# A change to a kernel

A Trainium2 kernel in Tile for eight cores. Each change is traced through the code before it is run; then its result is given, and at the end why.

## The inputs

From the reference program:

~~~python
kernel_name = 'mk_macaron_d1_jaxref_r4_72aa84'
~~~

The reference program's inputs, by name, type and shape, before any split over the cores:

~~~text
L0_attn_x: bfloat16 [8, 512, 512]
L0_attn_W_q: bfloat16 [512, 512]
L0_attn_W_k: bfloat16 [512, 128]
L0_attn_W_v: bfloat16 [512, 128]
L0_attn_W_o: bfloat16 [512, 512]
L0_ffn_w_gate: bfloat16 [512, 2048]
L0_ffn_w_up: bfloat16 [512, 2048]
L0_ffn_w_down: bfloat16 [2048, 512]
~~~

## The kernel

This version passes the check below.

~~~python
import numpy as np
import concourse.bass as bass
from concourse import mybir
BF = mybir.dt.bfloat16
F16 = mybir.dt.float16
F32 = mybir.dt.float32
I16 = mybir.dt.int16
U16 = mybir.dt.uint16
Alu = mybir.AluOpType
Act = mybir.ActivationFunctionType
AX = mybir.AxisListType.X
D, S, I = 512, 512, 2048
EPS = 1e-5
def input_shard_spec():
    return {"L0_attn_x": (("core_a", "core_b", "hbm"), None, None)}
def _tables():
    half = 16
    freqs = 1.0 / 10000.0 ** (np.arange(half, dtype=np.float32) / half)
    ang = np.arange(S, dtype=np.float32)[:, None] * freqs[None, :]
    cos, sin = np.cos(ang).astype(np.float32), np.sin(ang).astype(np.float32)
    c = np.zeros((32, S), np.float32)
    s = np.zeros((32, S), np.float32)
    c[0::2], c[1::2] = cos.T, cos.T
    s[0::2], s[1::2] = -sin.T, sin.T
    swap = np.zeros((128, 128), np.float32)
    for i in range(128):
        swap[i, i ^ 1] = 1.0
    r = np.float32(32.0 ** -0.25)
    return np.tile(c, (4, 1)) * r, np.tile(s, (4, 1)) * r, swap, np.eye(128, dtype=np.float32)
def kernel(tc, ins, outs):
    nc = tc.nc
    x_in = ins["L0_attn_x"]
    out = outs[0]
    V, A, G, PE = nc.vector, nc.scalar, nc.gpsimd, nc.tensor
    const = tc.sbuf_pool(name="const", bufs=1)
    work = tc.sbuf_pool(name="work", bufs=2)
    psum = tc.psum_pool(name="psum", bufs=1)
    with const as cp, work as wp, psum as pp, tc.manual_schedule():
        xb = [cp.tile([128, D], BF, name=f"xb{t}") for t in range(4)]
        xr = x_in[0].rearrange("(t p) d -> t p d", p=128)
        ctab, stab, swapm, eye = _tables()
        ident = cp.tile([128, 128], F16, name="ident")
        swp = cp.tile([128, 128], F16, name="swp")
        cos_t = cp.tile([128, S], F16, name="cos_t")
        sin_t = cp.tile([128, S], F16, name="sin_t")
        wg = [cp.tile([128, 4, 512], BF, name=f"wg{b}") for b in range(4)]
        wu = [cp.tile([128, 4, 512], BF, name=f"wu{b}") for b in range(4)]
        wd = [cp.tile([128, 4, 512], BF, name=f"wd{b}") for b in range(4)]
        wq = cp.tile([128, 4, 512], BF, name="wq")
        wk = cp.tile([128, 4, 128], BF, name="wk")
        wv = cp.tile([128, 4, 128], BF, name="wv")
        wo = cp.tile([128, 4, 512], BF, name="wo")
        gr = ins["L0_ffn_w_gate"].rearrange("(k p) i -> p k i", p=128)
        ur = ins["L0_ffn_w_up"].rearrange("(k p) i -> p k i", p=128)
        dr = ins["L0_ffn_w_down"].rearrange("(b p j) h -> b p j h", p=128, j=4)
        def ld_g(e, b):
            e.dma_start(out=wg[b][:], in_=gr[:, :, b * 512:(b + 1) * 512])
        def ld_u(e, b):
            e.dma_start(out=wu[b][:], in_=ur[:, :, b * 512:(b + 1) * 512])
        def ld_d(e, b):
            e.dma_start(out=wd[b][:], in_=dr[b])
        def ld_w(e, dst, name):
            e.dma_start(out=dst[:], in_=ins[name].rearrange("(k p) i -> p k i", p=128))
        sy, sc = nc.sync, nc.scalar
        sy.dma_start(out=xb[0][:], in_=xr[0])
        sc.dma_start(out=xb[1][:], in_=xr[1])
        G.dma_start(out=ident[:], in_=nc.inline_tensor(eye, name="eye_c")[:, :])
        ld_g(sy, 0)
        ld_u(sc, 0)
        sy.dma_start(out=xb[2][:], in_=xr[2])
        sy.dma_start(out=xb[3][:], in_=xr[3])
        ld_g(sy, 1)
        ld_u(sy, 1)
        ld_d(sy, 0)
        ld_g(sy, 2)
        ld_u(sy, 2)
        ld_d(sy, 1)
        ld_g(sy, 3)
        ld_u(sy, 3)
        ld_d(sy, 2)
        ld_d(sy, 3)
        ld_w(sy, wk, "L0_attn_W_k")
        ld_w(sy, wq, "L0_attn_W_q")
        ld_w(sy, wv, "L0_attn_W_v")
        ld_w(sy, wo, "L0_attn_W_o")
        G.dma_start(out=swp[:], in_=nc.inline_tensor(swapm, name="swap_c")[:, :])
        G.dma_start(out=cos_t[:], in_=nc.inline_tensor(ctab, name="cos_c")[:, :])
        G.dma_start(out=sin_t[:], in_=nc.inline_tensor(stab, name="sin_c")[:, :])
        nhalf = cp.tile([128, 1], F32, name="nhalf")
        G.memset(nhalf[:], -0.5)
        warm = cp.tile([128, 1], F32, name="warm")
        A.activation(warm[:], nhalf[:], Act.Silu)
        vv = cp.tile([128, 4, 4, 33], F16, name="vv")
        G.memset(vv[:], 1.0)
        turn = [0]
        def bank(tag="sa"):
            return pp.tile([128, 512], F32, name=tag, tag=tag, bufs=4 if tag == "sa" else 2)
        def bank2():
            turn[0] = (turn[0] + 1) % 3
            tag = "sb" if turn[0] == 0 else "sa"
            return [bank(tag), bank(tag)]
        def acc_tile(i, shape):
            return pp.tile(shape, F32, name=f"acc{i}", tag=f"acc{i}", bufs=1)
        def ln_stats(src):
            st = wp.tile([128, 6], F32, name="bnst", tag="bnst", bufs=3)
            V.bn_stats(st[:], src)
            return src, st
        def ln_rstd(sv):
            src, st = sv
            mv = wp.tile([128, 2], F32, name="bnmv", tag="bnmv", bufs=3)
            rs = wp.tile([128, 2], F32, name="bnrs", tag="bnrs", bufs=3)
            V.bn_aggr(mv[:], st[:])
            V.tensor_scalar(rs[:, 0:1], mv[:, 1:2], EPS, None, Alu.add)
            G.tensor_tensor(rs[:, 1:2], rs[:, 0:1], nhalf[:], Alu.pow)
            return src, mv, rs
        def ln_norm(sv):
            src, mv, rs = sv
            xn = wp.tile([128, D], F16, name="xn", tag="xn", bufs=3)
            V.tensor_scalar(xn[:], src, mv[:, 0:1], rs[:, 1:2], Alu.subtract, Alu.mult)
            return xn
        def ln_a(*srcs):
            sv = [ln_stats(x) for x in srcs]
            sv = [ln_rstd(x) for x in sv]
            return [ln_norm(x) for x in sv]
        def t_tile():
            return pp.tile([128, 4, 128], F16, name="tp", tag="sa", bufs=4)
        def ln_b(xn, dstT, t):
            tp = t_tile()
            for k in range(4):
                PE.transpose(tp[:, k, :], xn[:, k * 128:(k + 1) * 128], ident[:])
            A.copy(dstT[:, :, t * 128:(t + 1) * 128], tp[:])
        class Ffn:
            def __init__(self, xT, c0, n, tanh=False):
                self.xT, self.c0, self.n, self.tanh = xT, c0, n, tanh
                self.s, self.hs = {}, {}
            def mm(self, ps, w, b, j0, js):
                n = self.n
                lw = w[b][:].rearrange("p k (c j) -> p k j c", j=4)
                for j in js:
                    for k in range(4):
                        PE.matmul(ps[:, j * n:(j + 1) * n], lhsT=lw[:, k, j0 + j, :],
                                  rhs=self.xT[:, k, self.c0:self.c0 + n], start=(k == 0), stop=(k == 3))
            def gu(self, b):
                n, J = self.n, 512 // self.n
                s16 = wp.tile([128, 4, n], F16, name="s16", tag="s16", bufs=3)
                u16 = wp.tile([128, 4, n], F16, name="u16", tag="u16", bufs=2)
                for j0 in range(0, 4, J):
                    gp, up = bank2()
                    self.mm(gp, wg, b, j0, range(J))
                    A.activation(s16[:, j0:j0 + J, :], gp[:].rearrange("p (j n) -> p j n", j=J), Act.Silu)
                    self.mm(up, wu, b, j0, range(J))
                    A.copy(u16[:, j0:j0 + J, :], up[:].rearrange("p (j n) -> p j n", j=J))
                self.s[b] = s16, u16
            def gu_steps(self, b):
                n = self.n
                s16 = wp.tile([128, 4, n], F16, name="s16", tag="s16", bufs=3)
                u16 = wp.tile([128, 4, n], F16, name="u16", tag="u16", bufs=2)
                t16 = wp.tile([128, 4, n], F16, name="t16", tag="t16", bufs=1)
                g16 = wp.tile([128, 4, n], F16, name="g16", tag="g16", bufs=1)
                self.s[b] = s16, u16
                gp = bank("sb")
                gv = gp[:].rearrange("p (j n) -> p j n", j=4)
                self.mm(gp, wg, b, 0, (0, 1))
                yield
                self.mm(gp, wg, b, 0, (2, 3))
                A.activation(t16[:], gv, Act.Tanh, scale=0.5)
                A.copy(g16[:], gv)
                G.tensor_tensor(t16[:], t16[:], g16[:], Alu.mult)
                G.tensor_tensor(t16[:], t16[:], g16[:], Alu.add)
                yield
                up = bank("sb")
                self.mm(up, wu, b, 0, (0, 1))
                yield
                self.mm(up, wu, b, 0, (2, 3))
                A.copy(u16[:], up[:].rearrange("p (j n) -> p j n", j=4))
                G.tensor_tensor(s16[:], t16[:], u16[:], Alu.mult)
                yield
            def sp(self, b, hmul=None):
                for _ in self.sp_steps(b, hmul):
                    pass
            def sp_steps(self, b, hmul=None):
                n = self.n
                s16, u16 = self.s.pop(b)
                if self.tanh:
                    h = s16
                else:
                    h = wp.tile([128, 4, n], F16, name="h", tag="h", bufs=2)
                    V.tensor_tensor(h[:], s16[:], u16[:], Alu.mult)
                ab = wp.tile([128, 7, n], F16, name="ab", tag="ab", bufs=2)
                V.tensor_single_scalar(ab[:, 0:4, :].bitcast(U16), h[:].bitcast(U16), 0x7FFF, Alu.bitwise_and)
                V.tensor_scalar(ab[:, 4:7, :].bitcast(I16), ab[:, 0:3, :].bitcast(I16), 1, None, Alu.add)
                yield
                mx = wp.tile([128, 2, 2, n], F16, name="mx", tag="mx", bufs=1)
                V.tensor_tensor(mx[:, 0], ab[:, 2:5:2, :], ab[:, 3:6:2, :], Alu.max)
                V.tensor_tensor(mx[:, 1], ab[:, 2:5:2, :], ab[:, 3:6:2, :], Alu.min)
                yield
                th = wp.tile([128, 2, 2, n], F16, name="th", tag="th", bufs=1)
                a0 = ab[:, 1:5, :]
                pr = bass.AP(a0.tensor, a0.offset, [list(a0.ap[0]), [2 * n, 2], [3 * n, 2], [1, n]])
                def bc(i):
                    return mx[:, i].unsqueeze(2).to_broadcast([128, 2, 2, n])
                V.tensor_tensor(th[:], pr, bc(0), Alu.min)
                yield
                V.tensor_tensor(th[:], th[:], bc(1), Alu.max)
                mk = wp.tile([128, 4, n], F16, name="mk", tag="mk", bufs=2)
                V.tensor_tensor(mk[:], ab[:, 0:4, :], th[:].rearrange("p a b n -> p (a b) n"), Alu.is_ge)
                hs = wp.tile([128, 4, n], F16, name="hs", tag="hs", bufs=4)
                (hmul or G).tensor_tensor(hs[:], mk[:], h[:], Alu.mult)
                self.hs[b] = hs
                yield
            def dn(self, b, accs):
                hs = self.hs.pop(b)
                for tt, acc in enumerate(accs):
                    for j in range(4):
                        PE.matmul(acc[:], lhsT=hs[:, j, tt * 128:(tt + 1) * 128], rhs=wd[b][:, j, :],
                                  start=(b == 0 and j == 0), stop=(b == 3 and j == 3))
        x1 = [cp.tile([128, D], F32, name=f"x1_{t}") for t in range(4)]
        x2 = [cp.tile([128, D], F32, name=f"x2_{t}") for t in range(4)]
        xT1 = cp.tile([128, 4, S], F16, name="xT1")
        xT2 = cp.tile([128, 4, S], F16, name="xT2")
        xT3 = xT1
        qT = [cp.tile([128, S], F16, name=f"qT{m}") for m in range(4)]
        kT = cp.tile([128, S], F16, name="kT")
        def rope_proj(dst, lw, c0):
            n = 256
            ps = bank()
            for k in range(4):
                PE.matmul(ps[:, 0:n], lhsT=lw(k), rhs=xT2[:, k, c0:c0 + n], start=(k == 0), stop=(k == 3))
            q16 = wp.tile([128, n], F16, name="q16", tag="q16", bufs=3)
            A.copy(q16[:], ps[:, 0:n])
            return q16, dst, c0
        def rope_fin(st):
            q16, dst, c0 = st
            n = 256
            ps = bank("sb")
            PE.matmul(ps[:, 0:n], lhsT=swp[:], rhs=q16[:], start=True, stop=True)
            t1 = wp.tile([128, n], F16, name="t1", tag="t1", bufs=2)
            t2 = wp.tile([128, n], F16, name="t2", tag="t2", bufs=2)
            G.tensor_tensor(t1[:], q16[:], cos_t[:, c0:c0 + n], Alu.mult)
            V.tensor_tensor(t2[:], ps[:, 0:n], sin_t[:, c0:c0 + n], Alu.mult)
            V.tensor_tensor(dst[:, c0:c0 + n], t1[:], t2[:], Alu.add)
        def qkv(half):
            c0 = half * 256
            prev = rope_proj(kT, lambda k: wk[:, k, :], c0)
            for m in range(4):
                cur = rope_proj(qT[m], lambda k: wq[:, k, m * 128:(m + 1) * 128], c0)
                rope_fin(prev)
                prev = cur
            for i in range(2):
                t = 2 * half + i
                ps = bank()
                for k in range(4):
                    PE.matmul(ps[:, 0:128], lhsT=xT2[:, k, t * 128:(t + 1) * 128], rhs=wv[:, k, :], start=(k == 0), stop=(k == 3))
                A.copy(vv[:, t, :, 0:32], ps[:, 0:128].rearrange("p (g d) -> p g d", g=4))
            rope_fin(prev)
        def two():
            return [acc_tile(i, [128, 512]) for i in range(2)]
        def emit1(t0, acc):
            for i in range(2):
                V.scalar_tensor_tensor(x1[t0 + i][:], acc[i][:], 0.5, xb[t0 + i][:], Alu.mult, Alu.add)
            return ln_a(x1[t0][:], x1[t0 + 1][:])
        fa, fb = Ffn(xT1, 0, 256), Ffn(xT1, 256, 256)
        xn = ln_a(xb[0][:], xb[1][:])
        for t in range(2):
            ln_b(xn[t], xT1, t)
        fa.gu(0)
        xn = ln_a(xb[2][:], xb[3][:])
        fa.sp(0)
        for t in range(2):
            ln_b(xn[t], xT1, 2 + t)
        fa.gu(1)
        fa.sp(1)
        fa.gu(2)
        acc = two()
        fa.dn(0, acc)
        fa.sp(2)
        fa.gu(3)
        fa.dn(1, acc)
        fa.sp(3)
        fb.gu(0)
        fa.dn(2, acc)
        fb.sp(0)
        fb.gu(1)
        fa.dn(3, acc)
        xn = emit1(0, acc)
        fb.sp(1)
        fb.gu(2)
        acc = two()
        fb.dn(0, acc)
        fb.sp(2)
        fb.gu(3)
        A.activation(warm[:], nhalf[:], Act.Exp)
        for t in range(2):
            ln_b(xn[t], xT2, t)
        fb.sp(3, V)
        qkv(0)
        fb.dn(1, acc)
        fb.dn(2, acc)
        fb.dn(3, acc)
        xn = emit1(2, acc)
        for t in range(2):
            ln_b(xn[t], xT2, 2 + t)
        qkv(1)
        pend, av, o16 = {}, {}, {}
        cur = {}
        def score(t, m, g):
            if g == 0:
                cur["p"] = wp.tile([128, 4, 512], F16, name="p16", tag="p16", bufs=3)
                cur["n"] = wp.tile([128, 4], F32, name="nm", tag="nm", bufs=4)
            p16, nm = cur["p"], cur["n"]
            ps = bank()
            PE.matmul(ps[:], lhsT=qT[m][32 * g:32 * g + 32, t * 128:(t + 1) * 128],
                      rhs=kT[32 * g:32 * g + 32, :], start=True, stop=True)
            V.tensor_reduce(nm[:, g:g + 1], ps[:], AX, Alu.max, negate=True)
            A.activation(p16[:, g, :], ps[:], Act.Exp, bias=nm[:, g:g + 1])
            if g == 3:
                pT = wp.tile([128, 16, 128], F16, name="pT", tag="pT", bufs=4)
                nc.sync.dma_start_transpose(pT[:], p16[:].rearrange("p g k -> p (g k)"))
                pend[t, m] = pT
        def av_steps(t, m):
            if m == 0:
                o16[t] = wp.tile([128, 16, 32], F16, name="o16", tag="o16", bufs=2)
            if m % 2 == 0:
                av[0] = acc_tile(1, [128, 8, 33])
            a = av[0]
            pT = pend.pop((t, m))
            for g in range(4):
                for kt in range(4):
                    PE.matmul(a[:, 4 * (m % 2) + g, :], lhsT=pT[:, 4 * g + kt, :], rhs=vv[:, kt, g, :],
                              start=(kt == 0), stop=(kt == 3))
                if g < 3:
                    yield
            if m % 2 == 1:
                rc = wp.tile([128, 8], F32, name="rc", tag="rc", bufs=2)
                V.reciprocal(rc[:], a[:, :, 32])
                V.tensor_tensor(o16[t][:, 4 * m - 4:4 * m + 4, :], a[:, :, 0:32],
                                rc[:].unsqueeze(2).to_broadcast([128, 8, 32]), Alu.mult)
            yield
        def fin_steps(t):
            yield
            tp = t_tile()
            of = o16.pop(t)[:].rearrange("p h d -> p (h d)")
            for k in range(4):
                PE.transpose(tp[:, k, :], of[:, k * 128:(k + 1) * 128], ident[:])
            oT = wp.tile([128, 4, 128], F16, name="oT", tag="oT", bufs=2)
            A.copy(oT[:], tp[:])
            yield
            yield
            ps = bank()
            for k in range(4):
                PE.matmul(ps[:], lhsT=oT[:, k, :], rhs=wo[:, k, :], start=(k == 0), stop=(k == 3))
            yield
            V.tensor_tensor(x2[t][:], ps[:], x1[t][:], Alu.add)
            sv = ln_stats(x2[t][:])
            yield
            sv = ln_rstd(sv)
            yield
            xn = ln_norm(sv)
            yield
            ln_b(xn, xT3, t)
            yield
        yb = xb
        every = [cp.tile([128, 8, D], BF, name=f"every{t}") for t in range(4)]
        f2 = [Ffn(xT3, t * 128, 128, tanh=(t < 2)) for t in range(4)]
        acc2 = {}
        def emit2(t):
            V.scalar_tensor_tensor(yb[t][:], acc2[t][:], 0.25 if f2[t].tanh else 0.5, x2[t][:], Alu.mult, Alu.add)
        def fdn(t, b):
            if b == 0:
                acc2[t] = acc_tile(1 if t == 3 else 0, [128, 512])
            f2[t].dn(b, [acc2[t]])
            if b == 3:
                emit2(t)
        LAG = 3
        u = 0
        ready = -1
        def un(fn, i, *a):
            if 0 <= i < 16:
                return fn(f2[i // 4], i % 4, *a)
        def un_gu(i):
            un(lambda f, b: f.gu(b), i)
        def un_sp(i, eng=None):
            un(lambda f, b: f.sp(b, eng), i)
        def un_dn(i):
            if 0 <= i < 16:
                fdn(i // 4, i % 4)
        live = []
        def dn_steps(i):
            t, b = divmod(i, 4)
            if b == 0:
                acc2[t] = acc_tile(0, [128, 512])
            hs = f2[t].hs.pop(b)
            for j in range(4):
                PE.matmul(acc2[t][:], lhsT=hs[:, j, :], rhs=wd[b][:, j, :],
                          start=(b == 0 and j == 0), stop=(b == 3 and j == 3))
                if j < 3:
                    yield
            yield
            if b == 3:
                emit2(t)
            yield
        for s in range(17):
            if 9 <= s:
                live.append(f2[(s - 9) // 4].gu_steps((s - 9) % 4))
            if 11 <= s:
                live.append(f2[(s - 11) // 4].sp_steps((s - 11) % 4))
            if s >= LAG:
                live.append(av_steps((s - LAG) // 4, (s - LAG) % 4))
            if s >= 13:
                live.append(dn_steps(s - 13))
            if s >= 7 and s % 4 == 3:
                live.append(fin_steps((s - 7) // 4))
            for sub in range(4):
                if s < 16:
                    score(s // 4, s % 4, sub)
                for g in list(live):
                    if next(g, 0) == 0:
                        live.remove(g)
        u = 8
        A.activation(warm[:], nhalf[:], Act.Silu)
        assert u == 8
        orr = out.rearrange("r (t p) d -> t p r d", p=128)
        with tc.collective(replica_groups=[list(range(8))], shared_outs=[e[:] for e in every], sems=4) as cc:
            incs = {}
            def send(t):
                incs[t] = cc.remote_dma_broadcast_einops(every[t][:], yb[t][:], remote_sem=cc.sems[t], repeat="R p f -> S p R f")
            def recv(t):
                cc.wait_inc(cc.sems[t], incs[t], acquire=[every[t][:]])
                nc.sync.dma_start(out=orr[t], in_=every[t][:])
            un_sp(6)
            live.append(av_steps(3, 2))
            def drain():
                while live:
                    for g in list(live):
                        if next(g, 0) == 0:
                            live.remove(g)
            drain()
            un_gu(8)
            un_sp(7)
            un_dn(4)
            un_dn(5)
            live.append(av_steps(3, 3))
            drain()
            live.append(fin_steps(3))
            u = 9
            while u < 18:
                for _ in range(3):
                    for g in list(live):
                        if next(g, 0) == 0:
                            live.remove(g)
                if u == 12:
                    drain()
                un_gu(u)
                if u == 9:
                    un_dn(6)
                un_dn(u - 2)
                un_sp(u - 1 if u == 9 else -1, V)
                un_sp(u, V)
                if u == 11:
                    send(0)
                    send(1)
                if u == 14:
                    recv(0)
                    recv(1)
                    send(2)
                u += 1
            send(3)
            recv(2)
            recv(3)
~~~

## The check

Each version is built for the chip and then run in the instruction-level simulator with its race detector on. The run must end, and the outputs must be finite and agree with the reference within bounds. A version can fail by a data race, a semaphore race, a deadlock, NaN or inf, wrong values, a read of memory that it has not written, or a refusal by the build. The simulator fills memory that was never written with NaN and refuses most reads of bytes that still belong to an earlier tile. Tile gives a tile its slot at its first write; tiles of one tag take their slots in the order in which the code first writes them, while other ready work may be reordered; a deadlock over slots is found when the kernel is built.

## Change 1, to the kernel above

~~~diff
--- before.py
+++ after.py
@@ -155,25 +155,29 @@
                 n = self.n
                 s16 = wp.tile([128, 4, n], F16, name="s16", tag="s16", bufs=3)
                 u16 = wp.tile([128, 4, n], F16, name="u16", tag="u16", bufs=2)
-                t16 = wp.tile([128, 4, n], F16, name="t16", tag="t16", bufs=1)
-                g16 = wp.tile([128, 4, n], F16, name="g16", tag="g16", bufs=1)
                 self.s[b] = s16, u16
                 gp = bank("sb")
                 gv = gp[:].rearrange("p (j n) -> p j n", j=4)
                 self.mm(gp, wg, b, 0, (0, 1))
                 yield
                 self.mm(gp, wg, b, 0, (2, 3))
-                A.activation(t16[:], gv, Act.Tanh, scale=0.5)
-                A.copy(g16[:], gv)
-                G.tensor_tensor(t16[:], t16[:], g16[:], Alu.mult)
-                G.tensor_tensor(t16[:], t16[:], g16[:], Alu.add)
+                if self.tanh:
+                    t16 = wp.tile([128, 4, n], F16, name="t16", tag="t16", bufs=1)
+                    g16 = wp.tile([128, 4, n], F16, name="g16", tag="g16", bufs=1)
+                    A.activation(t16[:], gv, Act.Tanh, scale=0.5)
+                    A.copy(g16[:], gv)
+                    G.tensor_tensor(t16[:], t16[:], g16[:], Alu.mult)
+                    G.tensor_tensor(t16[:], t16[:], g16[:], Alu.add)
+                else:
+                    A.activation(s16[:], gv, Act.Silu)
                 yield
                 up = bank("sb")
                 self.mm(up, wu, b, 0, (0, 1))
                 yield
                 self.mm(up, wu, b, 0, (2, 3))
                 A.copy(u16[:], up[:].rearrange("p (j n) -> p j n", j=4))
-                G.tensor_tensor(s16[:], t16[:], u16[:], Alu.mult)
+                if self.tanh:
+                    G.tensor_tensor(s16[:], t16[:], u16[:], Alu.mult)
                 yield
             def sp(self, b, hmul=None):
                 for _ in self.sp_steps(b, hmul):
@@ -220,7 +224,9 @@
         xT2 = cp.tile([128, 4, S], F16, name="xT2")
         xT3 = xT1
         qT = [cp.tile([128, S], F16, name=f"qT{m}") for m in range(4)]
-        kT = cp.tile([128, S], F16, name="kT")
+        kz = [cp.tile([128, S], F16, name=f"kz{g}") for g in range(4)]
+        for g in range(4):
+            G.memset(kz[g][:], 0.0)
         def rope_proj(dst, lw, c0):
             n = 256
             ps = bank()
@@ -238,10 +244,15 @@
             t2 = wp.tile([128, n], F16, name="t2", tag="t2", bufs=2)
             G.tensor_tensor(t1[:], q16[:], cos_t[:, c0:c0 + n], Alu.mult)
             V.tensor_tensor(t2[:], ps[:, 0:n], sin_t[:, c0:c0 + n], Alu.mult)
-            V.tensor_tensor(dst[:, c0:c0 + n], t1[:], t2[:], Alu.add)
+            if dst is None:
+                for g in range(4):
+                    r = slice(32 * g, 32 * g + 32)
+                    V.tensor_tensor(kz[g][r, c0:c0 + n], t1[r, :], t2[r, :], Alu.add)
+            else:
+                V.tensor_tensor(dst[:, c0:c0 + n], t1[:], t2[:], Alu.add)
         def qkv(half):
             c0 = half * 256
-            prev = rope_proj(kT, lambda k: wk[:, k, :], c0)
+            prev = rope_proj(None, lambda k: wk[:, k, :], c0)
             for m in range(4):
                 cur = rope_proj(qT[m], lambda k: wq[:, k, m * 128:(m + 1) * 128], c0)
                 rope_fin(prev)
@@ -290,11 +301,11 @@
         fb.sp(2)
         fb.gu(3)
         A.activation(warm[:], nhalf[:], Act.Exp)
+        fb.dn(1, acc)
         for t in range(2):
             ln_b(xn[t], xT2, t)
         fb.sp(3, V)
         qkv(0)
-        fb.dn(1, acc)
         fb.dn(2, acc)
         fb.dn(3, acc)
         xn = emit1(2, acc)
@@ -309,8 +320,7 @@
                 cur["n"] = wp.tile([128, 4], F32, name="nm", tag="nm", bufs=4)
             p16, nm = cur["p"], cur["n"]
             ps = bank()
-            PE.matmul(ps[:], lhsT=qT[m][32 * g:32 * g + 32, t * 128:(t + 1) * 128],
-                      rhs=kT[32 * g:32 * g + 32, :], start=True, stop=True)
+            PE.matmul(ps[:], lhsT=qT[m][:, t * 128:(t + 1) * 128], rhs=kz[g][:], start=True, stop=True)
             V.tensor_reduce(nm[:, g:g + 1], ps[:], AX, Alu.max, negate=True)
             A.activation(p16[:, g, :], ps[:], Act.Exp, bias=nm[:, g:g + 1])
             if g == 3:
@@ -372,23 +382,11 @@
             if b == 3:
                 emit2(t)
         LAG = 3
-        u = 0
-        ready = -1
-        def un(fn, i, *a):
-            if 0 <= i < 16:
-                return fn(f2[i // 4], i % 4, *a)
-        def un_gu(i):
-            un(lambda f, b: f.gu(b), i)
-        def un_sp(i, eng=None):
-            un(lambda f, b: f.sp(b, eng), i)
-        def un_dn(i):
-            if 0 <= i < 16:
-                fdn(i // 4, i % 4)
-        live = []
+        live, spq = [], []
         def dn_steps(i):
             t, b = divmod(i, 4)
             if b == 0:
-                acc2[t] = acc_tile(0, [128, 512])
+                acc2[t] = acc_tile(1 if t == 2 else 0, [128, 512])
             hs = f2[t].hs.pop(b)
             for j in range(4):
                 PE.matmul(acc2[t][:], lhsT=hs[:, j, :], rhs=wd[b][:, j, :],
@@ -399,16 +397,19 @@
             if b == 3:
                 emit2(t)
             yield
-        for s in range(17):
-            if 9 <= s:
-                live.append(f2[(s - 9) // 4].gu_steps((s - 9) % 4))
-            if 11 <= s:
-                live.append(f2[(s - 11) // 4].sp_steps((s - 11) % 4))
-            if s >= LAG:
+        def run_step(s):
+            u = s - 9
+            if 0 <= u < 16:
+                live.append(f2[u // 4].gu_steps(u % 4))
+            for i, lag in ((u - 2, True), (u - 1, False)):
+                if 0 <= i < 16 and f2[i // 4].tanh == lag:
+                    spq.append(f2[i // 4].sp_steps(i % 4, None if lag else V))
+            if LAG <= s < 16 + LAG:
                 live.append(av_steps((s - LAG) // 4, (s - LAG) % 4))
-            if s >= 13:
-                live.append(dn_steps(s - 13))
-            if s >= 7 and s % 4 == 3:
+            for i, lag in ((u - 4, True), (u - 2, False)):
+                if 0 <= i < 16 and f2[i // 4].tanh == lag:
+                    live.append(dn_steps(i))
+            if s >= 7 and s % 4 == 3 and s < 20:
                 live.append(fin_steps((s - 7) // 4))
             for sub in range(4):
                 if s < 16:
@@ -416,9 +417,16 @@
                 for g in list(live):
                     if next(g, 0) == 0:
                         live.remove(g)
-        u = 8
+                for _ in range(len(spq)):
+                    if spq and next(spq[0], 0) == 0:
+                        spq.pop(0)
+            for g in spq:
+                for _ in g:
+                    pass
+            spq.clear()
+        for s in range(17):
+            run_step(s)
         A.activation(warm[:], nhalf[:], Act.Silu)
-        assert u == 8
         orr = out.rearrange("r (t p) d -> t p r d", p=128)
         with tc.collective(replica_groups=[list(range(8))], shared_outs=[e[:] for e in every], sems=4) as cc:
             incs = {}
@@ -427,43 +435,18 @@
             def recv(t):
                 cc.wait_inc(cc.sems[t], incs[t], acquire=[every[t][:]])
                 nc.sync.dma_start(out=orr[t], in_=every[t][:])
-            un_sp(6)
-            live.append(av_steps(3, 2))
-            def drain():
-                while live:
-                    for g in list(live):
-                        if next(g, 0) == 0:
-                            live.remove(g)
-            drain()
-            un_gu(8)
-            un_sp(7)
-            un_dn(4)
-            un_dn(5)
-            live.append(av_steps(3, 3))
-            drain()
-            live.append(fin_steps(3))
-            u = 9
-            while u < 18:
-                for _ in range(3):
-                    for g in list(live):
-                        if next(g, 0) == 0:
-                            live.remove(g)
-                if u == 12:
-                    drain()
-                un_gu(u)
-                if u == 9:
-                    un_dn(6)
-                un_dn(u - 2)
-                un_sp(u - 1 if u == 9 else -1, V)
-                un_sp(u, V)
-                if u == 11:
+            s = 17
+            while s < 24 or live:
+                run_step(s)
+                if s == 18:
                     send(0)
+                if s == 21:
                     send(1)
-                if u == 14:
                     recv(0)
+                if s == 23:
+                    send(2)
                     recv(1)
-                    send(2)
-                u += 1
+                s += 1
             send(3)
             recv(2)
             recv(3)
~~~

### Trace

**1. The diff in order.**
- `gu_steps`: `t16`, `g16` and the Tanh path go under `if self.tanh`. Otherwise `A.activation(s16[:], gv, Act.Silu)` writes `s16`. The final G multiply is also conditional.
- `kT` becomes four `kz` tiles, each [128, 512] F16, with G memsets to 0.0.
- `rope_fin` writes four partition slices when `dst is None`, and `qkv` passes None for k.
- `fb.dn(1, acc)` moves ahead of `ln_b`/`fb.sp(3, V)`/`qkv(0)`.
- `score` contracts over 128 partitions with `kz[g]`.
- The `un*` helpers go. `dn_steps` uses `acc1` for t == 2.
- A new `run_step(s)` with `spq` replaces the loop, and it also serves the collective section, where sends and recvs fall at s = 18, 21, 23 and the end.

**2. SBUF space.** Growth is 4 × 1024 − 1024 = 3072 bytes, and the total is near the limit, so it is summed in bytes per partition.

Const pool:
- `xb` 4096, `ident` and `swp` 512, tables 2048: 6656.
- `wg`, `wu`, `wd` 49152: 55808. `wq`, `wk`, `wv`, `wo` 10240: 66048.
- `nhalf` and `warm` padded 64, `vv` 1056: 67168.
- `x1`, `x2` 16384: 83552. `xT1`, `xT2` 8192: 91744.
- `qT` 4096, `kz` 4096: 99936. `every` 32768: 132704.

Work pool:
- Three norm tags 288, `xn` 3072, `s16` 6144, `u16` 4096: 13600.
- `t16`, `g16` 2048, `h` 4096, `ab` 7168, `mx` and `th` 4096, `mk` 4096, `hs` 8192: 43296.
- `q16` 1536, `t1` and `t2` 2048, `p16` 12288, `nm` 128, `pT` 16384: 75680.
- `o16` 2048, `rc` 64, `oT` 2048: 79840.

The sum is 212544. The Trainium skill on SBUF gives 224 KiB less 16 KiB, about 208 KiB, which is 212992. That leaves 448 bytes. It fits, but any builder-owned constants must fit there too, and those are not printed. This remains a residual risk.

**3. kz contents.** Does every row of `kz[g]` hold data before `score`? `G.memset(kz[g][:], 0.0)` covers 128 × 512. `qkv(0)` and `qkv(1)` then write rows 32g..32g+31 in columns 0–255 and 256–511. These overlaps are ordered by tile tracking. `score` computes `qT[m][:, cols]` against `kz[g]`: rows outside the group add q × 0 with finite q, so the product equals the old 32-row one. `qT[m]` is written in full by the else branch.

**4. Partition slices on VectorE.** `V.tensor_tensor(kz[g][r, ...], t1[r, :], t2[r, :], Alu.add)` starts output and both inputs at partition 32g, one quadrant. The Trainium skill's hang for two SBUF inputs starting in different quadrants needs differing starts, so this form is not one. `t1` and `t2` are fully written just before.

**5. Moved `fb.dn(1, acc)`.** `fb.hs[1]` was set by `fb.sp(1)`, and `fb.dn(0, acc)` came first with start. The order 0, 1, 2, 3 holds, and stop stays at b = 3.

**6. gu to sp.** `gu_steps` has four yields, and `run_step` gives four nexts, so all its code is emitted in step u = i. `self.s[b]` is set in the first next. For t < 2, sp(i) starts at u = i+2; otherwise at i+1. Both follow the gu.
- `s16`, 3 slots: s16(8) at u = 8 needs s16(5), read last by sp(5) at u = 7. s16(9) at u = 9 needs s16(6), read at u = 8. s16(10) at u = 10 needs s16(7), read at u = 9.
- `u16`, 2 slots: u16(10) at u = 10 needs u16(8), read by sp(8) at u = 9.

Every release is in the code ahead of its reuse.

**7. `spq` at the double step.** At u = 9 (s = 18) the queue holds sp(7) and sp(8). Subs 0 and 1 advance sp(7) twice each, finishing its four segments. Sub 2 pops it and advances sp(8) once; sub 3 advances sp(8) again; the tail loop exhausts the rest. The single-slot `mx` and `th` therefore never interleave between units.

**8. hs and dn.** Tanh units: sp at i+2, dn at i+4. Others: i+1 and i+2. Each `hs` is emitted a step before its dn. Ring of 4: hs(8) at u = 9 follows dn(4) at u = 8; hs(9) at u = 10 follows dn(5) at 9; hs(10) at 11 follows dn(6) at 10; hs(11) at 12 follows dn(7) at 11. No slot cycle appears.

**9. acc banks.** t = 1 uses `acc0` at s = 17..20, t = 2 uses `acc1` at s = 19..22, and t = 3 uses `acc0` from s = 23. Could the two open groups disturb each other? They sit in different banks, so one start does not clear the other's bits. av(3,3) at s = 18 emits all its code within four nexts, including the reads of `a`, before `acc1` is taken at s = 19. `emit2(0)` is the fifth next of dn(3), at s = 17 sub 0. dn(3) is earlier in `live` than dn(4), so the read precedes the reuse. `emit2(1)` falls at s = 21, before s = 23.

**10. fin and xT3.** fin(t) starts at s = 7+4t and needs eight nexts, so `ln_b` is emitted at s = 8+4t, sub 3. gu(4t) begins at s = 9+4t. For t = 3 this is 19, 20 and 21. av(3,3) at s = 18 fills `o16[3]` first. Other PSUM: `sb` serves a single gu at a time, gp then up, and `sa` carries score and fin as before.

**11. Loop end.** After s = 23 `live` still holds suspended generators, so s = 24 runs gu(15), s = 25 runs sp(15), s = 26 runs dn(15), and s = 27 runs `emit2(3)`. `live` then empties and `send(3)` follows.

**12. Sends and waits.** `send(0)` after s = 18 follows `emit2(0)` at 17; `send(1)` after 21 follows `emit2(1)` at 21; `send(2)` after 23 follows `emit2(2)` at 23. Each recv(t) comes after send(t) in code, on its own semaphore, so identical cores cannot wait in a circle. The last `dma_start_transpose` is at s = 15, ahead of the collective; Tile serializes transposes against sends. How the collective admits a faster core's writes is not printed.

**13. Values and names.** Tanh units yield 2·silu·u, matched by 0.25; Silu units use 0.5. Exp ends at s = 15, and Silu units begin at s = 17. Nothing remaining calls the removed helpers; `fdn` is merely unused.

**14. Weighing.** No slot cycle, unordered access or unwritten read was found. The riskiest new access is `rhs=kz[g][:]`, closed by `G.memset(kz[g][:], 0.0)` together with the four row writes. The remaining doubt is the 448 bytes of SBUF, which would show as a build refusal. The forecast is a pass.

Verdict before the run: it passes the check (chance of passing: 83 in 100).

### Result

The version passed the check.

## Why change 1 passed

A near version deadlocked:

~~~text
concourse.bass_interp.DeadlockException: Deadlock detected!
Tile mx_2225 (needed by I-2226, InstTensorTensor from kernel.py::198) is waiting for a slot of tag 'mx' (without tag= or offset=, a tile's tag is its name) of pool 'work' (bufs=1); all of that tag's slots are held by mx_2222.
If the tiles on a line above must be live at the same time, raise bufs= for their tag or give some of them another tag.
Core 0, ins I-2227, InstTensorTensor from kernel.py::199 deadlocked waiting for instruction I-2226, InstTensorTensor from kernel.py::198 to start in instruction I-2227
[cut]
~~~

From that version to this one:

~~~diff
--- before.py
+++ after.py
@@ -383,9 +383,9 @@
                 emit2(t)
         LAG = 3
-        live = []
+        live, spq = [], []
         def dn_steps(i):
             t, b = divmod(i, 4)
             if b == 0:
-                acc2[t] = acc_tile(0, [128, 512])
+                acc2[t] = acc_tile(1 if t == 2 else 0, [128, 512])
             hs = f2[t].hs.pop(b)
             for j in range(4):
@@ -404,5 +404,5 @@
             for i, lag in ((u - 2, True), (u - 1, False)):
                 if 0 <= i < 16 and f2[i // 4].tanh == lag:
-                    live.append(f2[i // 4].sp_steps(i % 4, None if lag else V))
+                    spq.append(f2[i // 4].sp_steps(i % 4, None if lag else V))
             if LAG <= s < 16 + LAG:
                 live.append(av_steps((s - LAG) // 4, (s - LAG) % 4))
@@ -418,4 +418,11 @@
                     if next(g, 0) == 0:
                         live.remove(g)
+                for _ in range(len(spq)):
+                    if spq and next(spq[0], 0) == 0:
+                        spq.pop(0)
+            for g in spq:
+                for _ in g:
+                    pass
+            spq.clear()
         for s in range(17):
             run_step(s)
~~~

The riskiest place is the change from lagged to unlagged units. At s = 18 (u = 9), `((u - 2, True), (u - 1, False))` selects two units at once, sp(7) and sp(8), and `mx` and `th` have `bufs=1`.

The near version put both generators in `live`, which advances them turn by turn. sp(7) writes `mx`, then yields. sp(8) then issues its `mx` write on the same V queue, before sp(7)'s `Alu.min` and `Alu.max` reads of `mx` through `bc`. That write needs sp(7)'s slot, while the reads that free it stand behind it in the same queue. The message shows this shape: `mx_2225` waits because all slots are "held by mx_2222". The message names only the tiles, but u = 9 is the only step that puts two sp generators with code left to issue into `live`, so the pair is sp(7)/sp(8).

Here `spq.append(...)` and `next(spq[0], 0)` advance only the head, and the tail loop exhausts the rest, so sp(7)'s reads of `mx` and `th` are all issued before sp(8) writes either. The kernel before the change never had two sp units open at once: it stepped units 0 to 5 in `live`, one per step, and ran the others whole through `sp`.

`acc_tile(1 if t == 2 else 0, ...)` likely prevents a second cycle: dn(8) starts at s = 19 while t = 1 holds `acc0` until s = 21. That half alone was not run. The check's rule, that tiles of one tag take slots in code order, would close a cycle here because `tc.manual_schedule()` keeps the remaining matmuls of t = 1 behind dn(8)'s first on the PE queue.

The trace in hindsight. The forecast was right. Step 7 decided it, by hand-running the double step at u = 9; step 9 closed the accumulator half with correct step numbers. One false statement, in step 8: "Each `hs` is emitted a step before its dn" holds for Silu units (i+1, i+2), but tanh units have sp at i+2 and dn at i+4, two steps. The ring count there is still right. The sum in step 2 recounts to 212544, 448 bytes under 212992; the pass settles the doubt that hidden constants would not fit. Step 12 rested on an unprinted matter, how the collective admits a faster core's writes; the simulator reported no fault there, which settles nothing about the chip.

To carry over. When stepped generators share tags with `bufs=1`, find the step where a lag changes and two are alive together, and check that the first one's reads are issued before the second one's first write.
